# A change to a kernel

A Trainium2 kernel in raw Bass. Each change is traced through the code before it is run; then its result is given, and at the end why.

## The inputs

From the reference program:

~~~python
kernel_name = 'mk_cond_seq_d2_seqx_r4_1e7ce3'
~~~

The reference program's inputs, by name, type and shape:

~~~text
x: float32 [8, 256, 256]
cond_1024: float32 [8, 256]
mask_BxSxSx11_ik0: int32 [8, 256, 256, 11]
L0_cond_W_self: float32 [256, 512]
L0_cond_b_self: float32 [256]
L0_cond_w_bias: float32 [11]
L0_cond_b_bias: float32 []
L0_cond_Wq: float32 [2, 256, 256]
L0_cond_bq: float32 [2, 256]
L0_cond_Wk: float32 [2, 256, 256]
L0_cond_bk: float32 [2, 256]
L0_cond_Wout: float32 [2, 16, 16, 256]
L0_cond_bout: float32 [2, 256]
L1_cond_Wm: float32 [256, 1536]
L1_cond_bm: float32 [1536]
L1_cond_Lam_re: float32 [64]
L1_cond_Lam_im: float32 [64]
L1_cond_B_re: float32 [64, 256]
L1_cond_B_im: float32 [64, 256]
L1_cond_C_re: float32 [256, 64]
L1_cond_C_im: float32 [256, 64]
L1_cond_D_diag: float32 [256]
L1_cond_log_step: float32 [64]
L1_cond_Wc: float32 [256, 512]
L1_cond_bc: float32 [512]
L1_cond_W1: float32 [256, 1024]
L1_cond_b1: float32 [1024]
L1_cond_W2: float32 [1024, 256]
L1_cond_b2: float32 [256]
~~~

## The kernel

This version passes the check below. Parts that the changes do not touch are left out, as marked.

~~~python
from contextlib import ExitStack
import numpy as np
import concourse.bass as bass
from concourse import mybir
F32 = mybir.dt.float32
F32R = mybir.dt.float32r
I32 = mybir.dt.int32
ALU = mybir.AluOpType
ACT = mybir.ActivationFunctionType
AX_X = mybir.AxisListType.X
P = 128
B = 8
N = 256
F = 256
KT = F // P
NT = N // P
# ... lines 17 to 19 left out
M = 20
L = 11
HM = H * M
HB = P // G
CH = 6
CR = CH * M
# ... lines 26 to 28 left out
KV = B * M
GB = 4
GR = GB * M
S = 64
FF = 4 * F
FT = FF // P
# ... lines 35 to 50 left out
C_SIGN = C_TIME + N
# ... lines 52 to 90 left out
def build(nc, dram):
    ctx = ExitStack()
    with ctx:
        def sb(name, shape, dt=F32):
            return ctx.enter_context(nc.sbuf_tensor(name, shape, dt))
        def sem(name):
            return ctx.enter_context(nc.semaphore(name))
        def f32(ap):
            return ap.bitcast(F32)
# ... lines 100 to 103 left out
        gsel_r = sb("gsel_r", [P, GB, CR], F32R)
# ... lines 105 to 109 left out
        w1 = stage[:, 0:2].rearrange("p a (b n) -> p (a b) n", n=FF)
        w2 = stage[:, 2:4].rearrange("p a (b n) -> p (a b) n", n=F)
        wself_h, wself_l = sb("wself_h", [P, KT, F], F32R), sb("wself_l", [P, KT, F], F32R)
        wq_h, wq_l = sb("wq_h", [P, KT, D * F], F32R), sb("wq_l", [P, KT, D * F], F32R)
        gl_h, gl_l = sb("gl_h", [P, FT, N], F32R), sb("gl_l", [P, FT, N], F32R)
        wk_h, wk_l, wout_h, wout_l = (g[:, k * FT // 2:(k + 1) * FT // 2].rearrange("p (k a) n -> p k (a n)", k=KT)
                                      for g in (gl_h, gl_l) for k in range(2))
        w1_h, w1_l = sb("w1_h", [P, KT, FF], F32R), sb("w1_l", [P, KT, FF], F32R)
        w2_h, w2_l = sb("w2_h", [P, FT, F], F32R), sb("w2_l", [P, FT, F], F32R)
        NMOD = 8 * KT
        late = sb("late", [P, KT * NMOD * P])
        wmod = late[:, :].rearrange("p (k n) -> p k n", k=KT)
# ... lines 122 to 124 left out
        condT = sb("condT", [P, KT, P])
        rows = sb("rows", [1, F + D * F])
        small = sb("small", [P, 2 * D * KT + NMOD + FT + 2 * KT])
        bq, bk, bmod, b12 = (small[:, a:b] for a, b in (
            (0, D * KT), (D * KT, 2 * D * KT), (2 * D * KT, 2 * D * KT + NMOD),
            (2 * D * KT + NMOD, 2 * D * KT + NMOD + FT + 2 * KT)))
        lbias = sb("lbias", [P, L + 1])
        wbias, bbias = lbias[:, 0:L], lbias[:, L:L + 1]
        xkv = sb("xkv", [P, KT, KV])
        xkv_h, xkv_l = sb("xkv_h", [P, KT, KV], F32R), sb("xkv_l", [P, KT, KV], F32R)
        nzkv = sb("nzkv", [P, KV], F32R)
# ... lines 136 to 142 stand in the diff
        sc = sb("sc", [P, 40])
        sci = sb("sci", [P, 1], I32)
        bri = sb("bri", [P, 2, F])
        bw = sb("bw", [P, 2, F])
        bt = sb("bt", [P, 3, F])
        bwT = sb("bwT", [P, KT, 2, P])
        cri = sb("cri", [P, 2, F])
        cw = sb("cw", [P, 2, F])
# ... lines 151 to 155 left out
        xT = sb("xT", [P, KT, N])
        x = sb("x", [P, NT, F])
        adj = sb("adj", [P, NT * D * M, L], I32)
        x_h, x_l = sb("x_h", [P, KT, N], F32R), sb("x_l", [P, KT, N], F32R)
# ... lines 160 to 197 left out
        sign = const[:, C_SIGN:C_SIGN + 1]
        fh, fl = v(6), v(7)
        kr, ki, kis, krs = v(23), v(24), v(26), v(27)
        tb = [v[:, k] for v in (res, y2_kept, uT) for k in range(2)]
        ps = ctx.enter_context(nc.psum_tensor("ps", [P, 8, 512], F32))
        ROWS, FEAT, SCORE, PROB, B6, B7 = 0, 1, 2, 4, 6, 7
        VO = PROB, B7
        def bank(n, *dims):
            size = int(np.prod(dims))
            return ps[:, n, 0:size] if len(dims) == 1 else ps[:, n, 0:size].rearrange(
                "p (a b) -> p a b", a=dims[0])
        s_const, s_wselfq, s_rows, s_small, s_lam, s_bri, s_cri, s_wmod = (sem(n) for n in (
            "const_loaded", "wselfq_loaded", "rows_loaded", "small_loaded", "lam_loaded", "b_loaded",
            "c_loaded", "wmod_loaded"))
# ... lines 212 to 214 left out
        high = sem("high_parts")
        low, low_mlp = sem("low_parts"), sem("low_parts_mlp")
        at = {n: k + 1 for k, n in enumerate(split_order)}
        parts = {"wself": (wself, wself_h, wself_l), "xkv": (xkv, xkv_h, xkv_l), "wk": (wk, wk_h, wk_l),
                 "wq": (wq, wq_h, wq_l), "wout": (wout, wout_h, wout_l), "w1": (w1, w1_h, w1_l),
                 "w2": (w2, w2_h, w2_l)}
        cleared, consts_r, cond_ready, qw_ready, kv_sums, nzkv_ready = (sem(n) for n in (
# ... lines 222 to 224 left out
        vo_ready, vo_hs, vo_ls, vo_spread, vo_copied = (sem(n) for n in (
            "vo_ready", "vo_h_ready", "vo_l_ready", "vo_spread", "vo_copied"))
        mod_ready, mod_copied, params_step = sem("mod_ready"), sem("mod_copied"), sem("params_ready")
        s5_step, turns, rot_ready, bw_ready, cw_ready, bwt_ready, bwt_copied = (sem(n) for n in (
            "s5_step", "turns_ready", "rot_ready", "bw_ready", "cw_ready", "bwt_ready", "bwt_copied"))
        tables_step, weights_step = sem("tables_step"), sem("weights_step")
        turn_parts, b_scales = sem("turn_parts_ready"), sem("b_scales_ready")
        s_xT, s_x, s_adj, s_out = (sem(n) for n in ("xT_loaded", "x_loaded", "adj_loaded", "out_stored"))
        x_high, x_low = sem("x_high"), sem("x_low")
# ... lines 234 to 242 left out
        pt_ready, pt_copied, attended, y_ready = (sem(n) for n in (
# ... lines 244 to 254 left out
        ff_ready, ff_copied, fft_ready, res_ready = (sem(n) for n in (
            "ff_ready", "ff_copied", "fft_ready", "res_ready"))
        block = ctx.enter_context(nc.Block())
        GIVEN = 1
        def waited(eng, signal, value):
            if not (isinstance(value, int) and value <= 0):
                eng.wait_ge(signal, value)
        def stepper(eng, chain):
            count = {}
            def step(ins, signal=chain):
                count[signal.name] = count.get(signal.name, 0) + 1
                ins.then_inc(signal, 1)
# ... lines 267 to 273 stand in the diff
            turn(None, None, B - 1, B - 2)
            turn(None, None, None, B - 1)
        @block.sync
        def _(sp):
            def load_xT(u):
                waited(sp, x_low, u)
                sp.dma_start(xT[:], dram["xT"][bass.ds(u, 1)].rearrange("b p k n -> (b p) k n")).then_inc(s_xT, 16)
            def load_adj(u):
                waited(sp, counted, u)
                waited(sp, label_floats, u)
                sp.dma_start(adj[:], dram["adj"][bass.ds(u, 1)].rearrange("b p t l -> (b p) t l")).then_inc(s_adj, 16)
            def load_x(u):
                waited(sp, y_ready, u)
# ... lines 287 to 297 left out
            for name in ("wk", "wq"):
                sp.dma_start(parts[name][0][:], dram[name]).then_inc(loaded[name], 16)
# ... lines 300 to 325 left out
        def _(pool):
# ... lines 327 to 341 left out
            def x_parts(u):
                pool.wait_ge(x_high, u + 1)
                pool.tensor_tensor(x_l[:], xT[:], f32(x_h[:]), ALU.subtract).then_inc(x_low, 1)
            def label_weights(u):
                pool.wait_ge(label_floats, u + 1)
                pool.tensor_tensor(weighed[:], weighed[:], wbias[:].unsqueeze(1).broadcast_to([P, NT * D * M, L]),
                                   ALU.mult).then_inc(label_weighed, 1)
            def key_blocks(u):
                waited(pool, scored, NT * u)
                keys = kh[:, :, bass.ds(u * M, M)]
                pool.tensor_tensor(kbd[:], keys.unsqueeze(2).broadcast_to([P, D * KT, HB, M]),
                                   const[:, C_KMASK:C_KMASK + HB].unsqueeze(1).unsqueeze(3)
# ... lines 354 to 359 stand in the diff
                                   ALU.mult).then_inc(vbd_ready, 1)
            def probabilities(u, t):
                pool.wait_ge(inverted, NT * u + t + 1)
                pool.tensor_tensor(soft[:, t], soft[:, t], srec[:, t].unsqueeze(2).broadcast_to([P, D * H, M]),
                                   ALU.mult).then_inc(probs_ready, 1)
            def rstd_of(u, k):
                pool.wait_ge(mv_s[k], NT * u + NT)
                pool.tensor_tensor(veps[:, k], mv[:, k, :, 1], eps[:], ALU.add).then_inc(veps_s[k], 1)
                pool.wait_ge(veps_s[k], u + 1)
                pool.tensor_tensor(rstd[:, k], veps[:, k], half[:], ALU.pow).then_inc(rstd_s[k], 1)
                pool.wait_ge(rstd_s[k], u + 1)
                pool.tensor_tensor(mrs[:, k], mv[:, k, :, 0], rstd[:, k], ALU.mult).then_inc(mrs_s[k], 1)
            def take_s5_params(u):
                waited(pool, a_ready, KT * u)
                pool.tensor_copy(cur_a[:], par_a[:, bass.ds(u, 1), :].rearrange("p b k -> p (b k)")).then_inc(cur_a_s, 1)
            def take_mlp_params(u):
                waited(pool, m_ready, KT * u)
                pool.tensor_copy(cur_f[:], par_f[:, bass.ds(u, 1), 0:4].rearrange("p b k -> p (b k)")).then_inc(cur_f_s, 1)
            def take_gate(u):
                pool.wait_ge(ff_copied, KT * (GIVEN + u))
                pool.tensor_copy(cur_g[:], par_f[:, bass.ds(u, 1), 4:8].rearrange("p b k -> p (b k)")).then_inc(cur_g_s, 1)
            def skip_term(u):
# ... lines 382 to 397 stand in the diff
                if ub is not None:
# ... lines 399 to 407 stand in the diff
                    rstd_of(ub, 1)
                if un is not None:
                    x_parts(un)
                if ua is not None:
                    rstd_of(ua, 0)
# ... lines 413 to 425 left out
            for part in (PI2_H, PI2_M, PI2_L):
                step(pool.tensor_scalar(w, n, part, None, ALU.mult))
                step(pool.tensor_tensor(th, th, w, ALU.subtract))
            step(pool.tensor_scalar(r, th, 1.0 / TWO_PI, None, ALU.mult))
            step(pool.tensor_scalar(fh, r, 4096.0, ROUND, ALU.mult, ALU.add))
            step(pool.tensor_scalar(fh, fh, ROUND, 1.0 / 4096, ALU.subtract, ALU.mult))
            step(pool.tensor_tensor(fl, r, fh, ALU.subtract), turn_parts)
            pool.wait_ge(kh_copied, D * KT)
            pool.wait_ge(s_const, 16)
# ... lines 435 to 445 stand in the diff
            step(pool.tensor_tensor(nr, a, cs, ALU.mult))
            step(pool.tensor_scalar(nr, nr, 1.0, None, ALU.subtract))
# ... lines 448 to 450 left out
            step(pool.tensor_tensor(den, den, e, ALU.add))
            step(pool.tensor_tensor(kr, nr, lr, ALU.mult))
            step(pool.tensor_tensor(e, ni, li, ALU.mult))
            step(pool.tensor_tensor(kr, kr, e, ALU.add))
            step(pool.tensor_tensor(ki, ni, lr, ALU.mult))
            step(pool.tensor_tensor(e, nr, li, ALU.mult))
            step(pool.tensor_tensor(ki, ki, e, ALU.subtract))
            step(pool.memset(c2, -1.0))
            step(pool.tensor_tensor(den, den, c2, ALU.pow))
            step(pool.tensor_tensor(kr, kr, den, ALU.mult))
            step(pool.tensor_tensor(ki, ki, den, ALU.mult))
# ... lines 462 to 472 stand in the diff
            def tokens_high(u):
                act.wait_ge(s_xT, 16 * u + 16)
                waited(act, feat_ready, u)
                act.activation(x_h[:], xT[:], ACT.Copy).then_inc(x_high, 1)
            def label_float(u):
                act.wait_ge(s_adj, 16 * u + 16)
                waited(act, label_sums, u)
                act.activation(weighed[:], adj[:], ACT.Copy).then_inc(label_floats, 1)
            def features_high(u):
                act.wait_ge(feat_ready, u + 1)
                act.activation(sf_h[:], bank(FEAT, KT, N), ACT.Copy).then_inc(feat_h, 1)
            def queries(u, d):
                act.wait_ge(q_ready, D * u + d + 1)
                for k in range(KT):
                    act.activation(qT[:, d, k], bank(ROWS + d, KT, N)[:, k], ACT.Identity,
                                   bias=bq[:, d * KT + k:d * KT + k + 1]).then_inc(q_copied, 1)
            def additive(u):
                act.wait_ge(addt_ready, u + 1)
                act.activation(addT[:], bank(PROB + 1, NT, P), ACT.Copy).then_inc(addt_copied, 1)
            def exponentials(u, t):
                act.wait_ge(shifted_s, NT * u + t + 1)
                act.activation(soft[:, t], soft[:, t], ACT.Exp).then_inc(exped, 1)
            def transposed(u, t):
                act.wait_ge(pt_ready, NT * u + t + 1)
                act.activation(pT[0:CR, t], ps[0:CR, PROB:PROB + D, 0:NC * P], ACT.Copy).then_inc(pt_copied, 1)
            def s5_input(u):
                act.wait_ge(lnt_ready[0], u + 1)
                act.wait_ge(cur_a_s, u + 1)
                for k in range(KT):
                    act.activation(uT[:, k], bank(B6, KT, N)[:, k], ACT.Identity, bias=cur_a[:, 2 + k:3 + k],
                                   scale=cur_a[:, k:k + 1]).then_inc(u_ready, 1)
            def mlp_input(u):
                act.wait_ge(lnt_ready[1], u + 1)
                act.wait_ge(cur_f_s, u + 1)
                waited(act, m_ls, u)
                for k in range(KT):
                    act.activation(mt[:, k], bank(B6, KT, N)[:, k], ACT.Identity, bias=cur_f[:, 2 + k:3 + k],
                                   scale=cur_f[:, k:k + 1]).then_inc(m_ready, 1)
            def gelus(u, q):
                if q == 0:
                    act.wait_ge(ff_ready, KT * (GIVEN + u))
                act.wait_ge(h_ready, FT // 2 * u + q + 1)
# ... lines 515 to 517 left out
                act.wait_ge(gelu_s, FT * u + 2 * q + 2)
                act.activation(gl_h[:, 2 * q:2 * q + 2], gl[:, 2 * q:2 * q + 2], ACT.Copy).then_inc(gl_hs, 1)
            def mlp_output(u):
                act.wait_ge(cur_g_s, u + 1)
                for k in range(KT):
# ... lines 523 to 551 stand in the diff
                    label_float(un)
                    tokens_high(un)
# ... lines 554 to 571 stand in the diff
            act.dma_start(small[:], dram["small"]).then_inc(s_small, 16)
            act.dma_start(lbias[:], dram["lbias"].broadcast_to([P, L + 1])).then_inc(s_small, 16)
            high_part("wself")
            high_part("xkv")
            tokens_high(0)
            high_part("wk")
            act.dma_start(bri[:], dram["b_ri"]).then_inc(s_bri, 16)
            act.dma_start(cri[:], dram["c_ri"]).then_inc(s_cri, 16)
            act.wait_ge(skv_ready, 1)
            act.activation(skv_h[:], bank(SCORE, KT, KV), ACT.Copy).then_inc(skv_hs, 1)
# ... lines 582 to 589 left out
            label_float(0)
            high_part("wout")
            queries(0, 0)
            queries(0, 1)
            act.wait_ge(turns, 2)
# ... lines 595 to 618 stand in the diff
            def three(out, wh, wl, xh, xl, first, last):
                pe.matmul(out, wh, xh, start=first, stop=False, skip_group_check=True)
                pe.matmul(out, wh, xl, start=False, stop=False, skip_group_check=True)
                return pe.matmul(out, wl, xh, start=False, stop=last, skip_group_check=True)
            def rowsums(u):
                pe.wait_ge(x_high, u + 1)
                pe.wait_ge(x_low, u + 1)
                waited(pe, q_copied, D * KT * u)
                for k in range(KT):
                    for part in (x_h, x_l):
                        last = pe.matmul(bank(ROWS, N), ones_r[:], part[:, k], start=k == 0 and part is x_h,
                                         stop=k == KT - 1 and part is x_l)
                last.then_inc(row_sums, 1)
            def features(u):
                waited(pe, y_ready, u)
# ... lines 634 to 639 left out
                for f in range(KT):
                    last = pe.matmul(bank(FEAT, KT, N)[:, f], qw[:, f * P:(f + 1) * P], nz[:], start=False,
                                     stop=f == KT - 1, skip_group_check=True)
                last.then_inc(feat_ready, 1)
            def queries(u, d):
# ... lines 645 to 647 left out
                for f in range(KT):
                    cols = slice(d * F + f * P, d * F + (f + 1) * P)
                    for k in range(KT):
                        last = three(bank(ROWS + d, KT, N)[:, f], wq_h[:, k, cols], wq_l[:, k, cols],
                                     sf_h[:, k], sf_l[:, k], k == 0, k == KT - 1)
                last.then_inc(q_ready, 1)
            def additive(u):
                pe.wait_ge(add_ready, 2 * u + 2)
                waited(pe, pt_copied, NT * u)
                for t in range(NT):
                    last = pe.transpose(bank(PROB + 1, NT, P)[:, t], addn[:, t].rearrange("p d m -> p (d m)"), ident)
                last.then_inc(addt_ready, 1)
            def scores(u, t):
# ... lines 661 to 714 left out
            def s5_in(u):
                pe.wait_ge(u_ready, KT * u + KT)
                for s in range(2):
                    for k in range(KT):
                        last = pe.matmul(bank(B6, 2, N)[:, s], bwT[:, k, s], uT[:, k], start=k == 0,
                                         stop=k == KT - 1)
                last.then_inc(bu_ready, 1)
            def s5_out(u):
                pe.wait_ge(cz_s, u + 1)
                for f in range(KT):
                    for s in range(2):
                        last = pe.matmul(bank(B6, KT, N)[:, f], cw[:, s, f * P:(f + 1) * P], cz[:, s],
                                         start=s == 0, stop=s == 1)
                last.then_inc(c_ready, 1)
            def s5_transposes(u):
                pe.wait_ge(a_ready, KT * (u + 1))
                for t in range(NT):
                    for k in range(KT):
                        last = pe.transpose(bank(B6, NT, F)[:, t, k * P:(k + 1) * P],
                                            aT[:, k, t * P:(t + 1) * P], ident)
                last.then_inc(at_ready, 1)
            def mlp_up(u, q):
# ... lines 737 to 741 left out
                if q >= 2:
                    pe.wait_ge(gelu_s, FT * u + 2 * q - 2)
                for j in range(2):
                    cols = slice((2 * q + j) * P, (2 * q + j + 1) * P)
                    for k in range(KT):
                        last = three(bank((PROB, B7)[q % 2], 2, N)[:, j], w1_h[:, k, cols],
                                     w1_l[:, k, cols], m_h[:, k], m_l[:, k], k == 0, k == KT - 1)
                last.then_inc(h_ready, 1)
            def mlp_down(u, q, ua):
                if q == 0 and ua is not None:
                    pe.wait_ge(shifted_s, NT * ua + 1)
                pe.wait_ge(gl_hs, FT // 2 * u + q + 1)
                pe.wait_ge(gl_ls, FT // 2 * u + q + 1)
                for f in range(KT):
                    cols = slice(f * P, (f + 1) * P)
                    for k in (2 * q, 2 * q + 1):
                        last = three(ps[:, SCORE + f, 0:N], w2_h[:, k, cols], w2_l[:, k, cols], gl_h[:, k],
                                     gl_l[:, k], k == 0, k == FT - 1)
                    if q == FT // 2 - 1:
                        last.then_inc(ff_ready, 1)
            def mlp_transposes(u):
                for k in range(KT):
                    pe.wait_ge(ff_copied, KT * (GIVEN + u) + k + 1)
                    for t in range(NT):
# ... lines 766 to 790 stand in the diff
                    s5_out(ub)
                if ua is not None:
# ... lines 793 to 819 stand in the diff
            for k in range(KT):
                pe.matmul(bank(B6, F), condT[:, k], wselfq[:, k], start=k == 0, stop=False)
            pe.wait_ge(s_rows, 16)
            pe.wait_ge(s_const, 16)
            pe.matmul(bank(B6, F), const[0:1, C_ROW:C_ROW + P], rows[:, 0:F], start=False, stop=True)\
                .then_inc(cond_ready, 1)
            pe.wait_ge(high, at["xkv"])
            pe.wait_ge(low, at["xkv"])
            for k in range(KT):
                for part in (xkv_h, xkv_l):
                    last = pe.matmul(bank(B7, KV), ones_r[:], part[:, k], start=k == 0 and part is xkv_h,
                                     stop=k == KT - 1 and part is xkv_l)
            last.then_inc(kv_sums, 1)
            rowsums(0)
            for f in range(KT):
# ... lines 835 to 837 left out
                if f == 0:
                    pe.wait_ge(qw_ready, 3)
                    pe.wait_ge(nzkv_ready, 4)
                last = pe.matmul(out, qw[:, cols], nzkv[:], start=False, stop=True, skip_group_check=True)
            last.then_inc(skv_ready, 1)
            features(0)
            pe.wait_ge(high, at["wk"])
            pe.wait_ge(low, at["wk"])
            pe.wait_ge(skv_hs, 1)
            pe.wait_ge(skv_ls, 1)
            for d in range(D):
                for f in range(KT):
                    cols = slice(d * F + f * P, d * F + (f + 1) * P)
                    for k in range(KT):
                        last = three(bank(SCORE + 1 + d, KT, KV)[:, f], wk_h[:, k, cols], wk_l[:, k, cols],
                                     skv_h[:, k], skv_l[:, k], k == 0, k == KT - 1)
                last.then_inc(kh_ready, 1)
            pe.wait_ge(high, at["wq"])
# ... lines 856 to 881 stand in the diff
            scores(0, 1)
            pe.wait_ge(high, at["wout"])
            pe.wait_ge(low, at["wout"])
            pe.wait_ge(kh_copied, D * KT)
            for g in range(B // GB):
                out, keys = ps[0:GR, VO[g], :], slice(g * GR, (g + 1) * GR)
                for k in range(KT):
# ... lines 889 to 919 stand in the diff
            def nonzero(u):
                dve.wait_ge(row_sums, u + 1)
                dve.tensor_scalar(nz[0:64], ps[0:64, ROWS, 0:N], 0.0, const[0:64, bass.ds(u + C_BSEL, 1)],
                                  ALU.not_equal, ALU.mult).then_inc(nz_ready, 1)
            def features_low(u):
                dve.wait_ge(feat_h, u + 1)
                dve.tensor_tensor(sf_l[:], bank(FEAT, KT, N), f32(sf_h[:]), ALU.subtract).then_inc(feat_l, 1)
            def label_counts(u):
                dve.wait_ge(s_adj, 16 * u + 16)
                dve.tensor_reduce(count[:], adj[:], AX_X, ALU.add).then_inc(counted, 1)
            def label_biases(u):
# ... lines 931 to 933 left out
                dve.tensor_reduce(vbias[:], weighed[:], AX_X, ALU.add).then_inc(label_sums, 1)
# ... lines 935 to 940 left out
                waited(dve, addt_ready, u)
                dve.tensor_copy(addn[:, :, :, 0:M].bitcast(F32R), addv[:]).then_inc(add_ready, 1)
                dve.wait_ge(add_ready, 2 * u + 1)
                dve.tensor_tensor(addn[:, :, :, M:2 * M].bitcast(F32R), addv[:], addn[:, :, :, 0:M],
                                  ALU.subtract).then_inc(add_ready, 1)
            def shift(u, t):
# ... lines 947 to 954 left out
            def sums(u, t):
                dve.wait_ge(exped, NT * u + t + 1)
                dve.tensor_reduce(ssum[:, t], soft[:, t], AX_X, ALU.add).then_inc(summed, 1)
                dve.wait_ge(summed, NT * u + t + 1)
                dve.reciprocal(srec[:, t], ssum[:, t]).then_inc(inverted, 1)
            def residual(u):
                dve.wait_ge(attended, u + 1)
                dve.wait_ge(s_x, 16 * u + 16)
                dve.scalar_tensor_tensor(out=y[:], in0=bank(FEAT, NT, F), scalar=0.0, in1=x[:], op0=ALU.max,
                                         op1=ALU.add).then_inc(y_ready, 1)
            def statistics(u, n):
                v = (y, y2)[n]
                dve.wait_ge((y_ready, y2_ready)[n], u + 1)
                for t in range(NT):
                    dve.bn_stats(st[:, n, t], v[:, t]).then_inc(stats_s[n], 1)
            def aggregate(u, n, op):
                dve.wait_ge(stats_s[n], NT * u + NT)
                op()
                for t in range(NT):
                    dve.bn_aggr(mv[:, n, t], st[:, n, t]).then_inc(mv_s[n], 1)
            def normalize(u, n):
                v = (y, y2)[n]
                dve.wait_ge(mrs_s[n], u + 1)
                for t in range(NT):
                    dve.tensor_scalar(ln[:, n, t], v[:, t], rstd[:, n, t:t + 1], mrs[:, n, t:t + 1],
                                      ALU.mult, ALU.subtract).then_inc(ln_s[n], 1)
            def scan(u):
# ... lines 982 to 991 left out
            def gated(u):
                dve.wait_ge(c_ready, u + 1)
                dve.wait_ge(gdu_ready, u + 1)
                for k in range(KT):
                    dve.scalar_tensor_tensor(out=aT[:, k], in0=bank(B6, KT, N)[:, k], scalar=cur_a[:, 4 + k:5 + k],
                                             in1=gdu[:, k], op0=ALU.mult, op1=ALU.add).then_inc(a_ready, 1)
            def s5_residual(u):
                dve.wait_ge(at_ready, u + 1)
                waited(dve, y2_copied, u)
                dve.tensor_tensor(y2[:], bank(B6, NT, F), y[:], ALU.add).then_inc(y2_ready, 1)
            def mlp_high(u):
                dve.wait_ge(m_ready, KT * u + KT)
                waited(dve, h_ready, FT // 2 * u)
                dve.tensor_copy(m_h[:], mt[:]).then_inc(m_hs, 1)
            def mlp_low(u):
                dve.wait_ge(m_hs, u + 1)
                dve.tensor_tensor(m_l[:], mt[:], f32(m_h[:]), ALU.subtract).then_inc(m_ls, 1)
            def gelu_low(u, q):
                dve.wait_ge(gl_hs, FT // 2 * u + q + 1)
                two = slice(2 * q, 2 * q + 2)
                dve.tensor_tensor(gl_l[:, two], gl[:, two], f32(gl_h[:, two]), ALU.subtract).then_inc(gl_ls, 1)
            def result(u):
                dve.wait_ge(fft_ready, u + 1)
                dve.wait_ge(s_out, 16 * (GIVEN + u))
                dve.tensor_tensor(res[:], bank(B7, NT, F), y2_kept[:], ALU.add).then_inc(res_ready, 1)
            def turn(un, ua, ub, uc):
                if ua is not None:
# ... lines 1019 to 1035 stand in the diff
                    gated(ub)
# ... lines 1037 to 1044 stand in the diff
                    aggregate(ub, 1, lambda: None if ua is None else sums(ua, 1))
                    normalize(ub, 1)
                if un is not None:
# ... lines 1048 to 1063 stand in the diff
                dve.tensor_tensor(part_l[:], whole[:], f32(part_h[:]), ALU.subtract).then_inc(low, 1)
            low_part("wself")
            low_part("xkv")
            dve.wait_ge(x_high, 1)
            dve.tensor_tensor(x_l[:], xT[:], f32(x_h[:]), ALU.subtract).then_inc(x_low, 1)
            dve.wait_ge(cond_ready, 1)
            dve.tensor_copy(qw[:], bank(B6, F)).then_inc(qw_ready, 1)
            dve.wait_ge(qw_ready, 1)
            for r in (32, 96):
                dve.tensor_tensor(qw[r:r + 32], ps[r:r + 32, B6, 0:F], f32(qw[r:r + 32]), ALU.subtract)\
                    .then_inc(qw_ready, 1)
# ... lines 1075 to 1087 left out
            dve.tensor_tensor(skv_l[:], bank(SCORE, KT, KV), f32(skv_h[:]), ALU.subtract).then_inc(skv_ls, 1)
# ... lines 1089 to 1107 left out
            dve.tensor_copy(rep_r[:].rearrange("p d k -> p (d k)"), const[:, C_REP:C_REP + D * HM]).then_inc(consts_r, 1)
# ... lines 1109 to 1111 left out
            dve.tensor_copy(gsel_r[:].rearrange("p b k -> p (b k)"), const[:, C_GSEL:C_GSEL + GB * CR])\
                .then_inc(consts_r, 1)
            shift(0, 0)
            shift(0, 1)
            for g in range(B // GB):
                sums(0, g)
                dve.wait_ge(vo_hs, g + 1)
# ... lines 1119 to 1124 stand in the diff
                              ALU.add).then_inc(mod_copied, 1)
            dve.wait_ge(mod_copied, 1)
            shift_a, scale_a, gate_a, shift_f, scale_f, gate_f, scale_c, shift_c = (
# ... lines 1128 to 1134 left out
            step(dve.tensor_tensor(pa[3], gate_a, per_feature(FT + KT), ALU.mult))
            step(dve.tensor_scalar(pt[:, 0], scale_f, 1.0, None, ALU.add))
            step(dve.tensor_scalar(pt[:, 1], scale_c, 1.0, None, ALU.add))
            step(dve.tensor_tensor(pf[0], pt[:, 0], pt[:, 1], ALU.mult))
            step(dve.tensor_tensor(pt[:, 2], shift_c, pt[:, 0], ALU.mult))
# ... lines 1140 to 1160 stand in the diff
           L1_cond_Lam_re, L1_cond_Lam_im, L1_cond_B_re, L1_cond_B_im, L1_cond_C_re, L1_cond_C_im,
           L1_cond_D_diag, L1_cond_log_step, L1_cond_Wc, L1_cond_bc, L1_cond_W1, L1_cond_b1, L1_cond_W2,
           L1_cond_b2):
# ... lines 1164 to 1209 left out
~~~

## The check

Each version is built for the chip and then run in the instruction-level simulator with its race detector on. The run must end, and the outputs must be finite and agree with the reference within bounds. A version can fail by a data race, a semaphore race, a deadlock, NaN or inf, wrong values, a read of memory that it has not written, or a refusal by the build. The simulator fills memory that was never written with NaN and refuses most reads of bytes that still belong to an earlier tile.

## Change 1, to the kernel above

~~~diff
--- before.py
+++ after.py
@@ -136,7 +136,7 @@
         qw = sb("qw", [P, F], F32R)
         skv_h, skv_l = sb("skv_h", [P, KT, KV], F32R), sb("skv_l", [P, KT, KV], F32R)
         kh = sb("kh", [P, D * KT, KV])
-        vo_h, vo_l = (w2_l[:, k * FT // 2:(k + 1) * FT // 2].rearrange("p (g a) n -> p g (a n)", g=B // GB)
+        vo_h, vo_l = (gl_h[:, k * FT // 2:(k + 1) * FT // 2].rearrange("p (g a) n -> p g (a n)", g=B // GB)
                       for k in range(2))
         vo_all = sb("vo_all", [P, B, D * F])
         lam = sb("lam", [P, 3])
@@ -267,7 +267,6 @@
                 eng.wait_ge(signal, count[signal.name])
             return step
         def all_turns(eng, turn):
-            turn(2, 1, 0, None)
             with eng.Fori(0, B - 3) as i:
                 turn(i + 3, i + 2, i + 1, i)
             turn(None, B - 1, B - 2, B - 3)
@@ -354,6 +353,7 @@
                                    .broadcast_to([P, D * KT, HB, M]), ALU.mult).then_inc(kbd_ready, 1)
             def value_blocks(u):
                 waited(pool, attended, u)
+                pool.wait_ge(vo_copied, u + 1)
                 pool.tensor_tensor(vbd[0:CR, :, :], vo_all[0:CR, bass.ds(u, 1), :]
                                    .rearrange("p b (d f) -> p (b d) f", d=D),
                                    const[0:CR, C_VMASK:C_VMASK + F].unsqueeze(1).broadcast_to([CR, D, F]),
@@ -382,16 +382,11 @@
                 pool.wait_ge(u_ready, KT * u + KT)
                 pool.tensor_tensor(gdu[:], uT[:], cur_a[:, 6:6 + KT].unsqueeze(2).broadcast_to([P, KT, N]), ALU.mult)\
                     .then_inc(gdu_ready, 1)
-            def mlp_low_part(name):
-                whole, part_h, part_l = parts[name]
-                pool.wait_ge(high, at[name])
-                pool.tensor_tensor(part_l[:], whole[:], f32(part_h[:]), ALU.subtract).then_inc(low_mlp, 1)
             def turn(un, ua, ub, uc):
                 if ub is not None:
                     take_s5_params(ub)
                     take_mlp_params(ub)
-                if uc is not None:
-                    take_gate(uc)
+                take_gate(uc)
                 if ua is not None:
                     label_weights(ua)
                     key_blocks(ua)
@@ -399,9 +394,6 @@
                     skip_term(ub)
                 if ua is not None:
                     value_blocks(ua)
-                if uc is None:
-                    mlp_low_part("w2")
-                if ua is not None:
                     probabilities(ua, 0)
                     probabilities(ua, 1)
                 if ub is not None:
@@ -435,11 +427,12 @@
             key_blocks(0)
             pool.wait_ge(s_small, 16 * 2)
             label_weights(0)
-            pool.wait_ge(vo_copied, 1)
+            pool.wait_ge(high, at["w1"])
+            pool.tensor_tensor(w1_l[:], w1[:], f32(w1_h[:]), ALU.subtract).then_inc(low_mlp, 1)
+            probabilities(0, 0)
+            probabilities(0, 1)
             pool.wait_ge(s_const_late, 16)
             value_blocks(0)
-            probabilities(0, 0)
-            probabilities(0, 1)
             pool.wait_ge(rot_ready, 2)
             cs, sn = rot[:, 0, 1:2], rot[:, 1, 1:2]
             nr, ni, den, e, c2 = v(20), v(21), v(22), v(25), v(28)
@@ -462,11 +455,19 @@
             step(pool.tensor_tensor(kis, ki, sign, ALU.mult))
             step(pool.tensor_tensor(krs, kr, sign, ALU.mult))
             step(pool.tensor_scalar(krs, krs, -1.0, None, ALU.mult), b_scales)
-            mlp_low_part("w1")
             rstd_of(0, 0)
-            x_parts(1)
-            pool.wait_ge(vo_copied, B)
+            label_weights(1)
+            key_blocks(1)
+            value_blocks(1)
             pool.wait_ge(params_step, 11)
+            take_s5_params(0)
+            take_mlp_params(0)
+            skip_term(0)
+            probabilities(1, 0)
+            probabilities(1, 1)
+            rstd_of(0, 1)
+            x_parts(2)
+            rstd_of(1, 0)
             all_turns(pool, turn)
         @block.scalar
         def _(act):
@@ -523,29 +524,28 @@
                     act.wait_ge(ff_ready, KT * (GIVEN + u) + k + 1)
                     act.activation(ffT[:, k], ps[:, SCORE + k, 0:N], ACT.Identity, bias=cur_g[:, 2 + k:3 + k],
                                    scale=cur_g[:, k:k + 1]).then_inc(ff_copied, 1)
+            def copy_values(b):
+                act.wait_ge(vo_spread, b + 1)
+                act.activation(vo_all[0:CR, b], ps[0:CR, B7, :], ACT.Copy).then_inc(vo_copied, 1)
             def keep_y2(u):
                 act.wait_ge(y2_ready, u + 1)
                 act.wait_ge(res_ready, GIVEN + u)
                 act.activation(y2_kept[:], y2[:], ACT.Copy).then_inc(y2_copied, 1)
             def turn(un, ua, ub, uc):
-                if uc is not None:
-                    gelus(uc, 0)
+                if ua is None and ub is not None:
+                    s5_input(ub)
+                gelus(uc, 0)
                 if ua is not None:
                     features_high(ua)
-                if ub is not None:
                     s5_input(ub)
-                if uc is None:
-                    high_part("w2")
-                else:
-                    gelus(uc, 1)
-                    keep_y2(uc)
+                gelus(uc, 1)
+                keep_y2(uc)
                 if ua is not None:
                     queries(ua, 0)
                     queries(ua, 1)
                     additive(ua)
-                if uc is not None:
-                    gelus(uc, 2)
-                    gelus(uc, 3)
+                gelus(uc, 2)
+                gelus(uc, 3)
                 if ua is not None:
                     exponentials(ua, 0)
                 if un is not None:
@@ -554,18 +554,15 @@
                 if ua is not None:
                     exponentials(ua, 1)
                     transposed(ua, 0)
+                mlp_output(uc)
+                if ua is not None:
                     transposed(ua, 1)
                 if ub is not None:
                     mlp_input(ub)
-                if uc is not None:
-                    mlp_output(uc)
             def high_part(name):
                 whole, part_h, _ = parts[name]
                 act.wait_ge(loaded[name], 16)
                 act.activation(part_h[:], whole[:], ACT.Copy).then_inc(high, 1)
-            def copy_values(b):
-                act.wait_ge(vo_spread, b + 1)
-                act.activation(vo_all[0:CR, b], ps[0:CR, (B7, B6)[b % 2], :], ACT.Copy).then_inc(vo_copied, 1)
             act.dma_start(wselfq[:], dram["wselfq"]).then_inc(s_wselfq, 16)
             act.dma_start(condT[:], dram["condT"]).then_inc(s_cond, 16)
             act.dma_start(rows[:], dram["rows"]).then_inc(s_rows, 16)
@@ -595,24 +592,39 @@
             for k in range(2):
                 act.activation(rot[:, k], tb[4 + k], ACT.Sin, scale=SIN_SCALE).then_inc(rot_ready, 1)
             additive(0)
+            high_part("w1")
             exponentials(0, 0)
             exponentials(0, 1)
             for g in range(B // GB):
                 act.wait_ge(vo_ready, g + 1)
                 act.activation(vo_h[0:GR, g], ps[0:GR, VO[g], :], ACT.Copy).then_inc(vo_hs, 1)
             copy_values(0)
-            high_part("w1")
             transposed(0, 0)
             transposed(0, 1)
-            copy_values(1)
-            copy_values(2)
-            copy_values(3)
             tokens_high(1)
             label_float(1)
+            copy_values(1)
+            high_part("w2")
+            features_high(1)
             act.wait_ge(bwt_ready, 1)
-            act.activation(bwT[:].rearrange("p k s q -> p (k s q)"), ps[:, 7, :], ACT.Copy).then_inc(bwt_copied, 1)
-            for b in range(4, B):
-                copy_values(b)
+            act.activation(bwT[:].rearrange("p k s q -> p (k s q)"), ps[:, PROB, :], ACT.Copy).then_inc(bwt_copied, 1)
+            queries(1, 0)
+            queries(1, 1)
+            additive(1)
+            s5_input(0)
+            copy_values(2)
+            exponentials(1, 0)
+            copy_values(3)
+            exponentials(1, 1)
+            label_float(2)
+            tokens_high(2)
+            copy_values(4)
+            transposed(1, 0)
+            copy_values(5)
+            transposed(1, 1)
+            copy_values(6)
+            copy_values(7)
+            mlp_input(0)
             all_turns(act, turn)
         @block.tensor
         def _(pe):
@@ -766,25 +778,36 @@
                         last = pe.transpose(bank(B7, NT, F)[:, t, k * P:(k + 1) * P],
                                             ffT[:, k, t * P:(t + 1) * P], ident)
                 last.then_inc(fft_ready, 1)
+            def spread(b):
+                if b == 0:
+                    pe.wait_ge(consts_r, 3)
+                    pe.wait_ge(vo_hs, B // GB)
+                    pe.wait_ge(vo_ls, B // GB)
+                waited(pe, vo_copied, b)
+                out = ps[0:CR, B7, :]
+                pe.matmul(out, gsel_r[0:GR, b % GB], vo_h[0:GR, b // GB], start=True, stop=False)
+                pe.matmul(out, gsel_r[0:GR, b % GB], vo_l[0:GR, b // GB], start=False, stop=True)\
+                    .then_inc(vo_spread, 1)
             def turn(un, ua, ub, uc):
-                if uc is not None:
-                    mlp_up(uc, 0)
                 if ua is not None:
                     rowsums(ua)
+                mlp_up(uc, 0)
+                if ua is not None:
                     features(ua)
+                    mlp_up(uc, 1)
                 if ub is not None:
                     ln_transposes(ub, 0)
-                if uc is not None:
-                    mlp_up(uc, 1)
-                if ub is not None:
-                    s5_in(ub)
                 if ua is not None:
                     queries(ua, 0)
                     queries(ua, 1)
+                    s5_in(ub)
                     additive(ua)
-                if uc is not None:
-                    mlp_up(uc, 2)
-                    mlp_up(uc, 3)
+                else:
+                    mlp_up(uc, 1)
+                    if ub is not None:
+                        s5_in(ub)
+                mlp_up(uc, 2)
+                mlp_up(uc, 3)
                 if ua is not None:
                     scores(ua, 0)
                 if ub is not None:
@@ -793,27 +816,28 @@
                     scores(ua, 1)
                 if ub is not None:
                     s5_transposes(ub)
-                if uc is not None:
-                    mlp_down(uc, 0, ua)
-                    mlp_down(uc, 1, ua)
+                mlp_down(uc, 0, ua)
+                mlp_down(uc, 1, ua)
                 if ua is not None:
                     own_features(ua)
                     prob_transposes(ua, 0)
-                if uc is not None:
-                    mlp_down(uc, 2, ua)
+                mlp_down(uc, 2, ua)
+                mlp_down(uc, 3, ua)
                 if ua is not None:
                     prob_transposes(ua, 1)
                     attend(ua, 0)
+                mlp_transposes(uc)
                 if ub is not None:
                     ln_transposes(ub, 1)
                 if ua is not None:
                     attend(ua, 1)
-                if uc is not None:
-                    mlp_down(uc, 3, ua)
-                    mlp_transposes(uc)
-                else:
-                    pe.wait_ge(high, at["w2"])
-                    pe.wait_ge(low_mlp, 2)
+            def modulations(tiles):
+                for j in tiles:
+                    for k in range(KT):
+                        last = pe.matmul(bank(B6, NMOD, B)[:, j], wmod[:, k, j * P:(j + 1) * P],
+                                         condT[:, k, 0:B], start=k == 0, stop=k == KT - 1, skip_group_check=True)
+                if j == NMOD - 1:
+                    last.then_inc(mod_ready, 1)
             pe.wait_ge(cleared, 4)
             pe.wait_ge(s_cond, 16)
             pe.wait_ge(s_wselfq, 16)
@@ -856,26 +880,9 @@
             pe.wait_ge(low, at["wq"])
             queries(0, 0)
             queries(0, 1)
-            def spread(b):
-                if b == 0:
-                    pe.wait_ge(consts_r, 3)
-                    pe.wait_ge(vo_hs, B // GB)
-                    pe.wait_ge(vo_ls, B // GB)
-                if b >= 2:
-                    pe.wait_ge(vo_copied, b - 1)
-                if b == 1:
-                    pe.wait_ge(mod_copied, 1)
-                out = ps[0:CR, (B7, B6)[b % 2], :]
-                pe.matmul(out, gsel_r[0:GR, b % GB], vo_h[0:GR, b // GB], start=True, stop=False)
-                pe.matmul(out, gsel_r[0:GR, b % GB], vo_l[0:GR, b // GB], start=False, stop=True)\
-                    .then_inc(vo_spread, 1)
-            def modulations(tiles):
-                for j in tiles:
-                    for k in range(KT):
-                        last = pe.matmul(bank(B6, NMOD, B)[:, j], wmod[:, k, j * P:(j + 1) * P],
-                                         condT[:, k, 0:B], start=k == 0, stop=k == KT - 1, skip_group_check=True)
-                if j == NMOD - 1:
-                    last.then_inc(mod_ready, 1)
+            pe.wait_ge(s_wmod, 16)
+            pe.wait_ge(qw_ready, 3)
+            modulations(range(0, NMOD // 2))
             additive(0)
             pe.wait_ge(consts_r, 2)
             scores(0, 0)
@@ -889,31 +896,50 @@
                     three(out, skv_h[:, k, keys], skv_l[:, k, keys], wout_h[:, k], wout_l[:, k], k == 0, False)
                 pe.matmul(out, const[0:1, C_ONE:C_ONE + GR], rows[:, F:F + D * F], start=False, stop=True,
                           skip_group_check=True).then_inc(vo_ready, 1)
-            pe.wait_ge(s_wmod, 16)
-            pe.wait_ge(qw_ready, 3)
-            modulations(range(0, NMOD // 2))
             own_features(0)
             spread(0)
             prob_transposes(0, 0)
+            prob_transposes(0, 1)
+            attend(0, 0)
+            attend(0, 1)
+            spread(1)
+            rowsums(1)
+            features(1)
             modulations(range(NMOD // 2, NMOD))
-            prob_transposes(0, 1)
-            spread(1)
-            attend(0, 0)
-            spread(2)
-            attend(0, 1)
-            spread(3)
             pe.wait_ge(bw_ready, 2)
-            pe.wait_ge(vo_copied, 4)
+            pe.wait_ge(pt_copied, NT)
             for k in range(KT):
                 for s in range(2):
-                    last = pe.transpose(ps[:, B7, (2 * k + s) * P:(2 * k + s + 1) * P], bw[:, s, k * P:(k + 1) * P],
+                    last = pe.transpose(ps[:, PROB, (2 * k + s) * P:(2 * k + s + 1) * P], bw[:, s, k * P:(k + 1) * P],
                                         ident)
             last.then_inc(bwt_ready, 1)
+            queries(1, 0)
+            queries(1, 1)
+            additive(1)
+            pe.wait_ge(mod_copied, 1)
+            ln_transposes(0, 0)
+            spread(2)
+            scores(1, 0)
             pe.wait_ge(bwt_copied, 1)
-            for b in range(4, B):
-                spread(b)
+            s5_in(0)
+            spread(3)
+            scores(1, 1)
+            pe.wait_ge(cw_ready, 2)
+            s5_out(0)
+            spread(4)
+            own_features(1)
+            prob_transposes(1, 0)
+            s5_transposes(0)
+            spread(5)
+            prob_transposes(1, 1)
+            spread(6)
+            attend(1, 0)
+            spread(7)
+            ln_transposes(0, 1)
+            attend(1, 1)
             pe.wait_ge(vo_copied, B)
-            pe.wait_ge(cw_ready, 2)
+            pe.wait_ge(high, at["w2"])
+            pe.wait_ge(low_mlp, 2)
             all_turns(pe, turn)
         @block.vector
         def _(dve):
@@ -1019,17 +1045,14 @@
                     nonzero(ua)
                 if ub is not None:
                     normalize(ub, 0)
-                if uc is not None:
-                    gelu_low(uc, 0)
+                gelu_low(uc, 0)
                 if ua is not None:
                     features_low(ua)
                     label_biases(ua)
-                if uc is not None:
-                    gelu_low(uc, 1)
+                gelu_low(uc, 1)
                 if ub is not None:
                     scan(ub)
-                if uc is not None:
-                    gelu_low(uc, 2)
+                gelu_low(uc, 2)
                 if ua is not None:
                     shift(ua, 0)
                 if ub is not None:
@@ -1037,8 +1060,7 @@
                 if ua is not None:
                     sums(ua, 0)
                     shift(ua, 1)
-                if uc is not None:
-                    gelu_low(uc, 3)
+                gelu_low(uc, 3)
                 if ub is not None:
                     s5_residual(ub)
                     statistics(ub, 1)
@@ -1048,16 +1070,13 @@
                     label_counts(un)
                 if ub is not None:
                     mlp_high(ub)
-                if ua is not None:
+                    mlp_low(ub)
+                if ua is None:
+                    result(uc)
+                else:
                     residual(ua)
                     statistics(ua, 0)
-                if ub is not None:
-                    if ua is None:
-                        mlp_low(ub)
-                    else:
-                        aggregate(ua, 0, lambda: mlp_low(ub))
-                if uc is not None:
-                    result(uc)
+                    aggregate(ua, 0, lambda: result(uc))
             def low_part(name):
                 whole, part_h, part_l = parts[name]
                 dve.wait_ge(high, at[name])
@@ -1119,6 +1138,27 @@
                 dve.tensor_tensor(vo_l[0:GR, g], ps[0:GR, VO[g], :], f32(vo_h[0:GR, g]), ALU.subtract)\
                     .then_inc(vo_ls, 1)
             label_counts(1)
+            dve.wait_ge(x_high, 2)
+            dve.tensor_tensor(x_l[:], xT[:], f32(x_h[:]), ALU.subtract).then_inc(x_low, 1)
+            residual(0)
+            statistics(0, 0)
+            aggregate(0, 0, lambda: None)
+            nonzero(1)
+            step = stepper(dve, weights_step)
+            dve.wait_ge(b_scales, 1)
+            dve.wait_ge(s_bri, 16)
+            step(dve.tensor_scalar(bt[:, 0], bri[:, 0], kr, None, ALU.mult))
+            step(dve.tensor_scalar(bt[:, 1], bri[:, 1], kis, None, ALU.mult))
+            step(dve.tensor_tensor(bw[:, 0], bt[:, 0], bt[:, 1], ALU.add), bw_ready)
+            step(dve.tensor_scalar(bt[:, 2], bri[:, 0], ki, None, ALU.mult))
+            step(dve.tensor_scalar(bt[:, 1], bri[:, 1], krs, None, ALU.mult))
+            step(dve.tensor_tensor(bw[:, 1], bt[:, 2], bt[:, 1], ALU.add), bw_ready)
+            dve.wait_ge(s_cri, 16)
+            step(dve.tensor_scalar(cw[:, 0], cri[:, 0], sign, -2.0, ALU.mult, ALU.mult), cw_ready)
+            step(dve.tensor_scalar(cw[:, 1], cri[:, 1], -2.0, None, ALU.mult), cw_ready)
+            features_low(1)
+            normalize(0, 0)
+            label_biases(1)
             step = stepper(dve, params_step)
             dve.wait_ge(mod_ready, 1)
             dve.tensor_tensor(mod[:], bank(B6, NMOD, B), bmod[:].unsqueeze(2).broadcast_to([P, NMOD, B]),
@@ -1140,21 +1180,22 @@
             step(dve.tensor_tensor(pf[1], pt[:, 2], shift_f, ALU.add))
             step(dve.tensor_copy(pf[2], gate_f))
             step(dve.tensor_tensor(pf[3], gate_f, per_feature(FT), ALU.mult))
-            step = stepper(dve, weights_step)
-            dve.wait_ge(b_scales, 1)
-            dve.wait_ge(s_bri, 16)
-            step(dve.tensor_scalar(bt[:, 0], bri[:, 0], kr, None, ALU.mult))
-            step(dve.tensor_scalar(bt[:, 1], bri[:, 1], kis, None, ALU.mult))
-            step(dve.tensor_tensor(bw[:, 0], bt[:, 0], bt[:, 1], ALU.add), bw_ready)
-            step(dve.tensor_scalar(bt[:, 2], bri[:, 0], ki, None, ALU.mult))
-            step(dve.tensor_scalar(bt[:, 1], bri[:, 1], krs, None, ALU.mult))
-            step(dve.tensor_tensor(bw[:, 1], bt[:, 2], bt[:, 1], ALU.add), bw_ready)
-            dve.wait_ge(s_cri, 16)
-            step(dve.tensor_scalar(cw[:, 0], cri[:, 0], sign, -2.0, ALU.mult, ALU.mult), cw_ready)
-            step(dve.tensor_scalar(cw[:, 1], cri[:, 1], -2.0, None, ALU.mult), cw_ready)
-            residual(0)
-            statistics(0, 0)
-            aggregate(0, 0, lambda: None)
+            shift(1, 0)
+            scan(0)
+            sums(1, 0)
+            shift(1, 1)
+            gated(0)
+            s5_residual(0)
+            statistics(0, 1)
+            aggregate(0, 1, lambda: sums(1, 1))
+            normalize(0, 1)
+            label_counts(2)
+            dve.wait_ge(high, at["w2"])
+            dve.tensor_tensor(w2_l[:], w2[:], f32(w2_h[:]), ALU.subtract).then_inc(low_mlp, 1)
+            mlp_high(0)
+            residual(1)
+            statistics(1, 0)
+            aggregate(1, 0, lambda: mlp_low(0))
             all_turns(dve, turn)
 def kernel(x, cond_1024, mask_BxSxSx11_ik0, L0_cond_W_self, L0_cond_b_self, L0_cond_w_bias, L0_cond_b_bias,
            L0_cond_Wq, L0_cond_bq, L0_cond_Wk, L0_cond_bk, L0_cond_Wout, L0_cond_bout, L1_cond_Wm, L1_cond_bm,
~~~

### Trace

1. Hunks, in order.
- `vo_h, vo_l` move from `w2_l` to `gl_h`.
- `all_turns` loses `turn(2, 1, 0, None)`.
- GpSimd: `value_blocks` gains `wait_ge(vo_copied, u + 1)`; `mlp_low_part` goes; the start is reordered and does units 1 and 2 by hand.
- ScalarE: `copy_values` reads only B7; `turn` reordered; bwT is copied from PROB; the start is unrolled.
- TensorE: `spread` uses B7 only; `turn` reordered; `modulations` is split around unit 0; bw transposes go to PROB.
- VectorE: `mlp_low(ub)` follows `mlp_high(ub)`; `result(uc)` enters `aggregate`; the start gains x_l(1), the unit 0 S5 part, w2_l and unit 1.

2. Turn coverage. With B=8 the loop runs i=0..4: first turn(3,2,1,0), middle turn(5,4,3,2), last turn(7,6,5,4). The tail gives (None,7,6,5), (None,None,7,6), (None,None,None,7). The start must therefore supply un 0-2, ua 0-1 and ub 0. TensorE has `rowsums(1)` to `attend(1, 1)` and `ln_transposes(0, 0)` to `ln_transposes(0, 1)`. ScalarE has `tokens_high(2)`, `label_float(2)`, `mlp_input(0)`. VectorE has `label_counts(2)` and `mlp_low(0)`. GpSimd has `x_parts(2)` and `rstd_of(1, 0)`. The sync engine's issue loop is left out.

3. Do vo_h and vo_l destroy live bytes in gl_h? The two halves of gl_h are wk_h and wk_l. The first vo_h write waits `vo_ready`, attached to a matmul after the kh matmuls that read both. Matmuls complete in program order. vo_l waits `vo_hs`. The views are [P,2,512], as D*F needs. At the other end, gelus(0,0) writes gl_h after `copy_values(7)`, which waits `vo_spread` 8, the last matmul reading vo_h and vo_l. wout_h and wout_l lie in gl_l, untouched by this move.

4. B7 with one buffer. VO[1] is read by ScalarE and VectorE; `spread(0)` waits `vo_hs` 2 and `vo_ls` 2. Then spread(b) waits vo_copied b, so spread(1) waits 1, spread(4) waits 4, spread(7) waits 7. The first mlp_up into B7 follows `pe.wait_ge(vo_copied, B)`. Reads and writes of the bank alternate under semaphores.

5. B6. Modulations of the first half wait `qw_ready` 3, after VectorE's reads of the cond result. Nothing else writes B6 before the second half. The second half's start flags clear bits, not data, so the first half survives. `mod` is read under `mod_ready`, and `pe.wait_ge(mod_copied, 1)` precedes ln_transposes(0,0). s5_in waits `u_ready` 2, s5_out waits `cz_s`, and s5_transposes waits `a_ready` 2. ln_transposes(0,1) needs normalized y2, which follows VectorE's read of B6 in s5_residual.

6. PROB. Is the bw transpose over live probabilities? `pe.wait_ge(pt_copied, NT)` is 2, so both unit 0 copies are finished; VO[0] was released before spread(0). additive(1) writes bank 5 while ScalarE reads bank 4, which are different banks. `bwt_copied` is waited before s5_in and before prob_transposes(1,0).

7. Cycle test, first part. TensorE's additive(0) follows the first modulations, which need only wmod and qw. ScalarE then does additive(0), the w1 high part and the exponentials. GpSimd waits high w1 before probabilities(0,0), and ScalarE has already issued it without needing those probabilities. VectorE gives sums(0,0), sums(0,1) and vo_l. TensorE spreads 0, ScalarE copies, GpSimd does value_blocks(0) with vo_copied 1, and attended reaches 1. VectorE's residual(0) releases features(1). b_scales needs rot and value_blocks(0), both reachable. The issue conditions of the wmod, w1 and w2 loads are left out.

8. Cycle test, second part. VectorE waits b_scales, makes bw and cw, then features_low(1), normalize(0,0) and label_biases(1). GpSimd after b_scales gives rstd_of(0,0), whose mv_s[0]=2 already came, and label_weights(1). TensorE passes modulations before waiting bw_ready 2, so mod_ready is not behind it. After params_step 11 GpSimd takes cur_a, ScalarE's s5_input(0) runs, then copy 2 and exp(1,0). spread(3) waits vo_copied 3, which is copy 2, before scores(1,1). VectorE's scan(0) needs s5_in(0), issued before spread(3). shift(1,1) needs scores(1,1). copy 3 comes before exp(1,1), matching spread(4)'s wait of 4.

9. Last part of the start. Copy 4 precedes transposed(1,0), and spread(5) waits 5. Copy 5 precedes transposed(1,1), and spread(6) waits 6 after prob_transposes(1,1). spread(7) waits copy 6, reached once transposed(1,1) is done. sums(1,1) sits inside aggregate(0,1), after at_ready 1 from s5_transposes(0), which TensorE issues before prob_transposes(1,1). mlp_input(0) has its transpose before attend(1,1). No circle appears.

10. x_l and x_low. VectorE writes x_l(1) after x_high 2, itself after feat_ready 1, so PE's reads are over. GpSimd's third increment waits x_high 3, behind feat_ready 2, and features(1) follows rowsums(1), which waited x_low 2. The two incrementing engines are ordered.

11. low_mlp. GpSimd and VectorE each add one. The printed wait is only for 2, the full sum, so neither can meet it alone. w2_l has no vo data any more, so its early write is free.

12. value_blocks(1) overwrites vbd after attended 1; value_blocks(2) waits attended 2 and vo_copied 3. ScalarE's writes of vo_all are thus ordered before each read. rstd_of(1,0) rewrites mrs after aggregate(1,0), later in VectorE's queue than normalize(0,0); residual(1) follows s5_residual(0), the last reader of y(0).

13. Turn(3,2,1,0). TensorE: rowsums waits q_copied 8, produced by queries(0) and (1). ScalarE's gelus(0,0), features_high(2), s5_input(1), gelus(0,1) match TensorE's mlp_up 0, features, mlp_up 1, ln_transposes. mlp_down 3 precedes prob_transposes(2,1), attend(2,0) and mlp_transposes(0). ScalarE runs mlp_output(0) before transposed(2,1), and attend(2,0) wants the t=0 copy as in the earlier interleaving; its wait lines are left out. mlp_low right after mlp_high is protected by `h_ready` 4*ub and m_hs. Middle turns shift all counts alike. In (None,None,7,6), s5_input(7) comes first and its transpose follows only mlp_up(6,0), which needs no new gelu. In the last turn only mlp_up, mlp_down and result remain.

14. Could wmod's bytes in `late` be rewritten sooner than TensorE reads them? residual(0) and features(1) now precede the second modulations, and normalize(0,0) precedes the mod_ready wait. The printed y, ln and nz definitions are missing, as are the other views of late. No printed line shows an overlap.

15. Weighing. The riskiest new access is vo_h/vo_l in gl_h; `vo_ready` closes its start and `vo_spread` 8 its end. Waits and banks balance on every printed path. The forecast is a pass, with the left-out views of `late` and the sync queue as the remaining doubt.

Verdict before the run: it passes the check (chance of passing: 80 in 100).

### Result

The version passed the check.

## Why change 1 passed

A near version failed with a data race:

~~~text
PsumBankConflict: PSUM bank conflict (core 0): PE WRITE(ps) and the earlier Activation READ(ps) both use PSUM bank 7, partitions 0-31, and nothing orders them: the earlier instruction is Activation instruction #62 and engine PE is only synchronized with Activation instructions through #61.
Prior Instruction I-583 : ACT Activation wait:S[vo_spread]>=8 out=[dt.float32@vo_all_set+3584:[[4096, 120], [1, 512]]] in=[dt.float32@ps_set+3584:[[4096, 120], [1, 512]], 0, 1, 0] func=ActivationFunctionType.Copy  update:S[vo_copied]++1
[cut]
~~~

From that version to this one:

~~~diff
--- before.py
+++ after.py
@@ -624,6 +624,6 @@
             transposed(1, 1)
             copy_values(6)
+            copy_values(7)
             mlp_input(0)
-            copy_values(7)
             all_turns(act, turn)
         @block.tensor
@@ -933,9 +933,10 @@
             spread(5)
             prob_transposes(1, 1)
+            spread(6)
             attend(1, 0)
-            spread(6)
+            spread(7)
             ln_transposes(0, 1)
             attend(1, 1)
-            spread(7)
+            pe.wait_ge(vo_copied, B)
             pe.wait_ge(high, at["w2"])
             pe.wait_ge(low_mlp, 2)
~~~

The easiest place to break is PSUM bank 7 at the end of the start. `spread(b)` now always writes `ps[0:CR, B7, :]`, and ScalarE's `copy_values(b)` reads it. Within the eight spreads, `waited(pe, vo_copied, b)` orders each overwrite after the previous copy. Nothing inside `spread` covers the last copy against the next user of the bank, `mlp_up(0, 1)`, which picks `(PROB, B7)[q % 2]`. That is covered by `pe.wait_ge(vo_copied, B)`, 8 copies, before `all_turns(pe, turn)`.

The near version lacked that wait and had `copy_values(7)` after `mlp_input(0)`. Its message names Activation instruction #62, a read of bank 7 waiting `vo_spread` >= 8, which is `copy_values(7)`. PE was synchronized only through #61, likely the last activation of `mlp_input(0)`, seen through the m parts. The PE write is likely that `mlp_up(0, 1)`; the message does not name it. The message supplies the rule that decides: two engines on one bank and the same partitions must be ordered. The PSUM page states it too, by bank and quadrant.

The other new overlaps are closed as well. `vo_h` and `vo_l` in `gl_h` start after `vo_ready` and end before `copy_values(7)`, which precedes `gelus(0, 0)`. The bw transposes enter `PROB` after `pe.wait_ge(pt_copied, NT)`.

On a chip. No chip run of this version is shown, and a pass in the simulator leaves that open.

The trace in hindsight. The forecast was right. Step 4 decided it: it names `pe.wait_ge(vo_copied, B)` before the first `mlp_up` into B7, the very wait the near version lacked. A step is false. Step 13 says "In the last turn only mlp_up, mlp_down and result remain"; `turn(None, None, None, B - 1)` also runs `take_gate`, the gelus, `gelu_low`, `keep_y2`, `mlp_output` and `mlp_transposes`. Steps 8 and 13 leaned on left-out lines for the waits of `shift`, `scan` and `attend`, and step 14 on the missing definitions. The pass settles, for the simulator, the doubts about the views of `late` and the sync queue's load order.

To carry over. When a PSUM bank that two engines hand back and forth is narrowed to one buffer and then passes to another user, check that the writer waits for the last copy too, not only for the copies between its own writes.
